# Reordering the three-term split matmuls, moving their waits into the first product of each step, separating the packed tail product, and shortening the PE warm-up

A Trainium2 kernel in raw Bass, reviewed for correctness before it was run.

## The reference

~~~python
import numpy as np
import jax
import jax.numpy as jnp
def _softmax(x, axis=-1):
    return jax.nn.softmax(x, axis=axis)
def _gelu(x):
    return jax.nn.gelu(x, approximate=True)
def _silu(x):
    return jax.nn.silu(x)
def _sigmoid(x):
    return jax.nn.sigmoid(x)
def _layernorm(x, axis=-1, eps=1e-05):
    m = jnp.mean(x, axis=axis, keepdims=True)
    v = jnp.var(x, axis=axis, keepdims=True)
    return (x - m) / jnp.sqrt(v + eps)
def _scatter_add(tgt, idx, src, axis=0):
    return tgt.at[idx].add(src)
def _segment_sum(src, seg, n):
    return jax.ops.segment_sum(src, seg, n)
kernel_name = 'mk_adj_resnorm_d1_adj_r2_5c7c2e'
def setup_inputs(seed: int=0):
    np.random.seed(seed)
    _w = jnp.asarray
    def _rec_inputs():
        import jax
        import jax.numpy as jnp
        _gk = jax.random.key(seed)
        x = 7.22e-05 + 1 * jax.random.normal(jax.random.fold_in(_gk, 1), (1354, 512), jnp.float32)
        _a = jax.random.bernoulli(jax.random.fold_in(_gk, 2), 0.0014771, (1354, 1354))
        _a = jnp.logical_or(_a, jnp.swapaxes(_a, -1, -2))
        _a = jnp.logical_or(_a, jnp.eye(1354, dtype=bool))
        _af = _a.astype(jnp.float32)
        _d = jnp.maximum(_af.sum(-1), 1.0) ** (-0.5)
        _af = _af * _d[..., :, None] * _d[..., None, :]
        adj = _af
        return (x, adj)
    x, adj = _rec_inputs()
    def _L0_gnn_setup():
        import jax, jax.numpy as jnp
        import numpy as np
        N = 4096
        D = 512
        def adjacent_mat(adj):
            adj = adj + jnp.eye(adj.shape[0], dtype=adj.dtype)
            deg = jnp.sum(adj, axis=1)
            dinv = jnp.where(deg > 0, deg ** (-0.5), 0.0).astype(adj.dtype)
            return dinv[:, None] * adj * dinv[None, :]
        key = jax.random.key(seed)
        k1, k2 = jax.random.split(key)
        x = jax.random.normal(k1, (N, D), dtype=jnp.float32)
        Coefficient2 = 1e-08 * jnp.ones((N, N), dtype=jnp.float32)
        A = jax.random.uniform(k2, (N, N), dtype=jnp.float32)
        return {'x': x, 'Coefficient2': Coefficient2, 'A': A}
    _L0_gnn_all = _L0_gnn_setup()
    _L0_gnn_in = {k: v for k, v in _L0_gnn_all.items() if k in ()}
    del _L0_gnn_all
    return {'x': x, 'adj': adj}
def reference(x, adj):
    import jax
    import jax.numpy as jnp
    def _L0_gnn_ref(x, Coefficient2, A):
        import jax, jax.numpy as jnp
        import numpy as np
        N = 4096
        D = 512
        def adjacent_mat(adj):
            adj = adj + jnp.eye(adj.shape[0], dtype=adj.dtype)
            deg = jnp.sum(adj, axis=1)
            dinv = jnp.where(deg > 0, deg ** (-0.5), 0.0).astype(adj.dtype)
            return dinv[:, None] * adj * dinv[None, :]
        A_c = jax.lax.stop_gradient(A)
        adj = adjacent_mat((A_c + A_c.T) * 0.5)
        y = Coefficient2 @ adj
        y = y @ x
        return y
    x = _layernorm(x + _L0_gnn_ref(x, adj, adj), axis=-1)
    return x
_drawn_inputs = setup_inputs
def setup_inputs(seed=0):
    import zlib
    import numpy as np
    out = dict(_drawn_inputs(seed))
    spreads = {}
    factors = {}
    for name, (base, spread) in spreads.items():
        noise = np.random.default_rng([zlib.crc32(name.encode()), seed]).standard_normal(out[name].shape)
        drawn = base * np.exp(spread * noise) if base else spread * noise
        out[name] = jnp.asarray(drawn.astype(out[name].dtype))
    for name, factor in factors.items():
        out[name] = (out[name] * factor).astype(out[name].dtype)
    return out
~~~

## The kernel before

This version passed the check below.

~~~python
import concourse.bass as bass
from concourse import mybir
from contextlib import ExitStack
def gcn_residual_layernorm_kernel(nc: bass.Bass, x: bass.AP, adj: bass.AP, out: bass.AP):
    fp32 = mybir.dt.float32
    f32r = mybir.dt.float32r
    ALU = mybir.AluOpType
    ACT = mybir.ActivationFunctionType
    P = 128
    N, D = x.shape
    NT = (N + P - 1) // P
    TAIL = N - (NT - 1) * P
    FULL = NT - 1
    G1 = 6
    G2 = NT - G1
    SW = G1 * P
    NBANK = 8
    TRB = (6, 7)
    NSPLIT = 4
    NX = 4
    EPS = 1e-5
    WARM, WARM2 = 5, 8
    S_AHEAD = 3
    AHEAD = 2
    BIG = 1e38
    TR = 4
    DUP1 = 48
    DUP2 = TAIL - DUP1
    PASS2 = [*range(FULL - 1), FULL, FULL - 1]
    ACC2 = [FULL, *range(G1, FULL)]
    U_ORDER = [*range(G1), *ACC2]
    def rows(t):
        return TAIL if t == NT - 1 else P
    def bank2(m):
        return (7, 0, 1, 2, 6)[m - G1]
    BANK3 = (3, 4)
    LAST3 = (5, 6)
    chunks = []
    chunks_after = []
    rowchunks_after = []
    for k in range(NT):
        cuts = sorted({*range(k, NT, TR)} if k else {*range(0, G1, TR), *range(G1, NT, TR)}) + [NT]
        for i0, i1 in zip(cuts, cuts[1:]):
            chunks.append(("row", k, i0, i1))
        rowchunks_after.append(len(chunks))
        for i in range(k + 1, NT, TR):
            chunks.append(("col", k, i, min(i + TR, NT)))
        chunks_after.append(len(chunks))
    def step_chunks(k):
        return range(chunks_after[k - 1] if k else 0, chunks_after[k])
    N1, N2 = NT, 2 * NT
    NN = N2 + 2 * NT
    HALVES = ((0, G1), (G1, NT))
    X_USES = [len(range(s, NT, NX)) for s in range(NX)]
    def at_split(i, h):
        return i * 2 + (N2 + h)
    def at_slot(e, h):
        return (N2 + 2 * e + h) % NSPLIT
    ctx = ExitStack()
    with ctx:
        def sb(name, shape, dt=fp32):
            return ctx.enter_context(nc.sbuf_tensor(name, shape, dt))
        def sem(name):
            return ctx.enter_context(nc.semaphore(name))
        A = sb("A", [P, NT, N])
        S = sb("S", [P, 2, N])
        AT = sb("AT", [P, NT, N])
        w_hi = sb("w_hi", [P, NSPLIT, SW], f32r)
        w_lo = sb("w_lo", [P, NSPLIT, SW], f32r)
        v_hi = sb("v_hi", [P, NT, D], f32r)
        v_lo = sb("v_lo", [P, NT, D], f32r)
        v_x = sb("v_x", [P, D], f32r)
        xs = sb("xs", [P, NX, D])
        ident = sb("ident", [P, P])
        ident2 = sb("ident2", [P, P])
        sums = sb("sums", [P, NT, 2])
        deg = sb("deg", [P, NT])
        positive = sb("positive", [P, NT])
        power = sb("power", [P, NT])
        dinv = sb("dinv", [P, NT])
        dinvh = sb("dinvh", [P, NT])
        mhalf = sb("mhalf", [P, 1])
        stats = sb("stats", [P, 2, 6])
        mv = sb("mv", [P, 2, 2])
        veps = sb("veps", [P, 2])
        rstd = sb("rstd", [P, 2])
        bank = [ctx.enter_context(nc.psum_tensor(f"bank{b}", [P, 512], fp32)) for b in range(NBANK)]
        strip_here = [sem(f"strip_here{k}") for k in range(NT)]
        first_here = [sem(f"first_here{j}") for j in range(4)]
        tail_here = sem("tail_here")
        warm_done = sem("warm_done")
        kept = sem("kept")
        deg_done = sem("deg_done")
        x_here = [sem(f"x_here{s}") for s in range(NX)]
        consts = sem("consts")
        fills = sem("fills")
        tr_done = sem("tr_done")
        tr_out = sem("tr_out")
        diag_done = sem("diag_done")
        s_done = sem("s_done")
        mask_done = sem("mask_done")
        pow_done = sem("pow_done")
        dinv_done = sem("dinv_done")
        hi_done = sem("hi_done")
        lo_done = sem("lo_done")
        z_hi = sem("z_hi")
        z_lo = sem("z_lo")
        mm_done = sem("mm_done")
        acc_done = sem("acc_done")
        dinvh_done = sem("dinvh_done")
        u_raw = sem("u_raw")
        u_hi = sem("u_hi")
        u_lo = sem("u_lo")
        z_packed = sem("z_packed")
        u_packed = sem("u_packed")
        s_packed = sem("s_packed")
        at_packed = [sem(f"at_packed{j}") for j in range(2)]
        res_done = sem("res_done")
        half_done = sem("half_done")
        st_done = sem("st_done")
        ag_done = sem("ag_done")
        ve_done = sem("ve_done")
        rs_done = sem("rs_done")
        ln_done = sem("ln_done")
        out_done = [sem(f"out_done{e}") for e in range(2)]
        block = ctx.enter_context(nc.Block())
        def wait_acc(eng, m):
            if m == G1 - 1:
                eng.wait_ge(mm_done, N1)
            elif m == ACC2[-1]:
                eng.wait_ge(mm_done, N2)
            else:
                eng.wait_ge(acc_done, m + 1 if m < G1 else G1 + ACC2.index(m))
        @block.sync
        def _(sp):
            def load_x(k):
                if k >= NX:
                    sp.wait_ge(z_hi, k - NX + 1)
                    sp.wait_ge(z_lo, k - NX + 1)
                sp.dma_start(xs[:rows(k), k % NX, :], x[k * P:k * P + rows(k), :]).then_inc(x_here[k % NX], 16)
            def load_residual(i, e, p):
                sp.dma_start(xs[:p, e, :], x[bass.ds(i * P, p), :]).then_inc(x_here[e], 16)
            def blocks(t0, t1):
                return A[:, t0:t1, 0:P], adj[t0 * P:t1 * P, 0:P].rearrange("(t p) c -> p t c", p=P)
            sp.dma_start(*blocks(0, TR)).then_inc(first_here[0], 16)
            sp.dma_start(*blocks(TR, G1)).then_inc(first_here[1], 16)
            sp.dma_start(A[:, 0, P:SW], adj[0:P, P:SW]).then_inc(first_here[1], 16)
            sp.dma_start(*blocks(G1, FULL)).then_inc(first_here[2], 16)
            sp.dma_start(A[0:64, FULL, 0:P], adj[FULL * P:FULL * P + 64, 0:P]).then_inc(first_here[3], 16)
            sp.dma_start(A[64:TAIL, FULL, 0:P], adj[FULL * P + 64:N, 0:P]).then_inc(first_here[3], 16)
            sp.dma_start(A[:, 0, SW:N], adj[0:P, SW:N]).then_inc(first_here[3], 16)
            load_x(0)
            for k in range(1, NT):
                r, c = k * P, (k + 1) * P
                if k == 1:
                    sp.dma_start(A[0:64, FULL, P:N], adj[FULL * P:FULL * P + 64, P:N]).then_inc(tail_here, 16)
                    sp.dma_start(A[64:TAIL, FULL, P:N], adj[FULL * P + 64:N, P:N]).then_inc(tail_here, 16)
                if k < FULL:
                    sp.dma_start(A[:, k, r:N], adj[r:c, r:N]).then_inc(strip_here[k], 16)
                if k + 1 < FULL:
                    sp.dma_start(A[:, k + 1:FULL, r:c],
                                 adj[c:FULL * P, r:c].rearrange("(t p) c -> p t c", p=P)).then_inc(strip_here[k], 16)
                load_x(k)
            for e in range(2):
                k = (X_USES[e] - 1) * NX + e
                sp.wait_ge(z_hi, k + 1)
                sp.wait_ge(z_lo, k + 1)
                load_residual(e, e, P)
            def words(ap):
                return ap.bitcast(fp32)
            def pack_v(done):
                sp.dma_start(words(v_hi[TAIL:TAIL + DUP1, FULL, :]), words(v_lo[0:DUP1, FULL, :])).then_inc(done, 16)
                sp.dma_start(words(v_x[TAIL:TAIL + DUP2, :]), words(v_lo[DUP1:TAIL, FULL, :])).then_inc(done, 16)
                sp.dma_start(words(v_x[0:64, :]), words(v_hi[0:64, FULL, :])).then_inc(done, 16)
                sp.dma_start(words(v_x[64:TAIL, :]), words(v_hi[64:TAIL, FULL, :])).then_inc(done, 16)
            def pack_w(n, s, c0, c1, done):
                sp.wait_ge(hi_done, n + 1)
                sp.wait_ge(lo_done, n + 1)
                sp.dma_start(words(w_hi[TAIL:TAIL + DUP1, s, c0:c1]), words(w_hi[0:DUP1, s, c0:c1])).then_inc(done, 16)
                sp.dma_start(words(w_lo[TAIL:TAIL + DUP2, s, c0:c1]), words(w_hi[DUP1:TAIL, s, c0:c1])).then_inc(done, 16)
            def pack_at(i, e, m):
                c = (FULL - G1) * m
                pack_w(at_split(i, 1), at_slot(e, 1), c, c + m, at_packed[e])
            def store(i, e, p):
                sp.wait_ge(ln_done, i + 1)
                sp.dma_start(out[bass.ds(i * P, p), :], xs[:p, e, :]).then_inc(out_done[e], 16)
            def refill(i, e, p):
                sp.wait_ge(out_done[e], i * 8 - 8 * e)
                load_residual(i, e, p)
            sp.wait_ge(z_lo, NT)
            pack_v(z_packed)
            n = N1 + PASS2.index(FULL)
            pack_w(n, n % NSPLIT, 0, N - SW, s_packed)
            sp.wait_ge(mm_done, N2 - 1)
            sp.wait_ge(u_lo, G1 + 1)
            pack_v(u_packed)
            pack_at(0, 0, P)
            with sp.Fori(0, FULL - 3, 2) as i:
                for e in range(2):
                    pack_at(i + (e + 1), 1 - e, P)
                    store(i + e, e, P)
                    refill(i + (e + 2), e, P)
            pack_at(FULL - 1, 1, P)
            pack_at(FULL, 0, TAIL)
            store(FULL - 2, 0, P)
            refill(FULL, 0, TAIL)
            store(FULL - 1, 1, P)
            store(FULL, 0, TAIL)
            sp.wait_ge(out_done[0], 16 * ((NT + 1) // 2))
            sp.wait_ge(out_done[1], 16 * (NT // 2))
        @block.gpsimd
        def _(pool):
            nc.gpsimd.memset(ident[:], 0.0).then_inc(fills, 1)
            nc.gpsimd.memset(ident2[:], 0.0).then_inc(fills, 1)
            pool.wait_ge(fills, 2)
            nc.gpsimd.affine_select(out=ident[:], in_=ident[:], compare_op=ALU.not_equal, fill=1.0, base=0,
                                    pattern=[[-1, P]], channel_multiplier=1).then_inc(consts, 1)
            nc.gpsimd.affine_select(out=ident2[:], in_=ident2[:], compare_op=ALU.not_equal, fill=2.0, base=0,
                                    pattern=[[-1, P]], channel_multiplier=1).then_inc(consts, 1)
            nc.gpsimd.memset(mhalf[:], -0.5).then_inc(consts, 1)
            pool.wait_ge(consts, 3)
            nc.gpsimd.memset(AT[64:P, FULL, :], 0.0).then_inc(consts, 1)
            pool.wait_ge(consts, 4)
            for k in range(NT):
                p, r = rows(k), k * P
                pool.wait_ge(tr_done, (chunks_after[k - 1] if k else 0) + 1)
                nc.gpsimd.tensor_tensor(A[:p, k, r:r + p], A[:p, k, r:r + p], ident2[:p, :p],
                                        ALU.add).then_inc(diag_done, 1)
                pool.wait_ge(deg_done, k + 1)
                nc.gpsimd.tensor_tensor(power[:p, k:k + 1], deg[:p, k:k + 1], mhalf[:p, :],
                                        ALU.pow).then_inc(pow_done, 1)
            def root(i, e, p):
                pool.wait_ge(ve_done, i + 1)
                nc.gpsimd.tensor_tensor(rstd[:p, e:e + 1], veps[:p, e:e + 1], mhalf[:p, :],
                                        ALU.pow).then_inc(rs_done, 1)
            with pool.Fori(0, FULL - 1, 2) as i:
                for e in range(2):
                    root(i + e, e, P)
            root(FULL, 0, TAIL)
        def split_source(n):
            if n < N1:
                return S[:rows(n), n % 2, 0:SW], rows(n), SW
            k = PASS2[n - N1]
            return A[:rows(k), k, SW:N], rows(k), N - SW
        def slot(w, n):
            src, p, width = split_source(n)
            return w[:p, n % NSPLIT, 0:width]
        def at_source(i, h, m):
            k0, k1 = HALVES[h]
            return AT[:, k0:k1, bass.ds(i * P, m)]
        def at_part(w, e, h, m):
            k0, k1 = HALVES[h]
            return w[:, at_slot(e, h), 0:(k1 - k0) * m].rearrange("p (k c) -> p k c", c=m)
        @block.scalar
        def _(act):
            def hi(n):
                if n < N1:
                    act.wait_ge(s_done, 2 * n + 1)
                else:
                    act.wait_ge(kept, PASS2[n - N1] + 1)
                if n >= NSPLIT:
                    act.wait_ge(mm_done, n - NSPLIT + 1)
                nc.scalar.activation(slot(w_hi, n), split_source(n)[0], ACT.Copy).then_inc(hi_done, 1)
            def at_hi(i, e, h, m):
                act.wait_ge(mm_done, at_split(i, h) - (NSPLIT - 1))
                nc.scalar.activation(at_part(w_hi, e, h, m), at_source(i, h, m), ACT.Copy).then_inc(hi_done, 1)
            def u_high(m):
                act.wait_ge(mm_done, N1 + PASS2.index(m) + 1)
                if m < G1:
                    act.wait_ge(u_raw, m + 1)
                    nc.scalar.activation(v_hi[:, m, :], A[:, m, 0:D], ACT.Copy).then_inc(u_hi, 1)
                else:
                    p = rows(m)
                    wait_acc(act, m)
                    nc.scalar.activation(v_hi[:p, m, :], bank[bank2(m)][:p, :], ACT.Copy,
                                         scale=dinvh[:p, m:m + 1]).then_inc(u_hi, 1)
            def evacuate(c):
                kind, k, i0, i1 = chunks[c]
                act.wait_ge(tr_done, c + 1)
                src = bank[TRB[c % 2]]
                if kind == "row":
                    w = min(i1 * P, N) - i0 * P
                    nc.scalar.activation(AT[:rows(k), k, i0 * P:i0 * P + w], src[:rows(k), 0:w],
                                         ACT.Copy).then_inc(tr_out, 1)
                    return
                full = min(i1, FULL)
                if full > i0:
                    ins = nc.scalar.activation(AT[:, i0:full, k * P:(k + 1) * P],
                                               src[:, 0:(full - i0) * P].rearrange("p (t c) -> p t c", c=P),
                                               ACT.Copy)
                if i1 == NT:
                    ins = nc.scalar.activation(AT[:TAIL, FULL, k * P:(k + 1) * P],
                                               src[:TAIL, (FULL - i0) * P:(NT - i0) * P], ACT.Copy)
                ins.then_inc(tr_out, 1)
            def keep(k):
                act.wait_ge(s_done, 2 * k + 2)
                nc.scalar.activation(A[:rows(k), k, SW:N], S[:rows(k), k % 2, SW:N], ACT.Copy).then_inc(kept, 1)
            act.wait_ge(consts, 4)
            nc.scalar.activation(AT[:, 0, 0:1], ident[:, 0:1], ACT.Copy).then_inc(warm_done, 1)
            act.wait_ge(warm_done, 1)
            for k in range(NT):
                cols = range(rowchunks_after[k], chunks_after[k])
                if k <= S_AHEAD:
                    for c in range(chunks_after[k - 1] if k else 0, rowchunks_after[k]):
                        evacuate(c)
                    if k:
                        keep(k - 1)
                for c in cols[:1 if k else 0]:
                    evacuate(c)
                hi(k)
                for c in cols[1 if k else 0:]:
                    evacuate(c)
                if S_AHEAD <= k < NT - 1:
                    for c in range(chunks_after[k], rowchunks_after[k + 1]):
                        evacuate(c)
                p = rows(k)
                act.wait_ge(dinv_done, k + 1)
                act.wait_ge(x_here[k % NX], 16 * (k // NX + 1))
                nc.scalar.activation(v_hi[:p, k, :], xs[:p, k % NX, :], ACT.Copy,
                                     scale=dinv[:p, k:k + 1]).then_inc(z_hi, 1)
                if k >= S_AHEAD:
                    keep(k)
            for n in range(N1, N1 + 3):
                hi(n)
            act.wait_ge(dinvh_done, NT)
            for m in range(G1):
                wait_acc(act, m)
                nc.scalar.activation(A[:, m, 0:D], bank[m][:, :], ACT.Copy,
                                     scale=dinvh[:, m:m + 1]).then_inc(u_raw, 1)
            hi(N1 + 3)
            for n in range(N1 + 4, N2):
                hi(n)
                if n - N1 - 4 < G1:
                    u_high(n - N1 - 4)
            at_hi(0, 0, 0, P)
            at_hi(0, 0, 1, P)
            at_hi(1, 1, 0, P)
            for m in ACC2:
                u_high(m)
            at_hi(1, 1, 1, P)
            with act.Fori(2, FULL - 1, 2) as i:
                for e in range(2):
                    at_hi(i + e, e, 0, P)
                    at_hi(i + e, e, 1, P)
            at_hi(FULL, 0, 0, TAIL)
            at_hi(FULL, 0, 1, TAIL)
        @block.vector
        def _(dve):
            def lo(n):
                dve.wait_ge(hi_done, n + 1)
                if n >= NSPLIT:
                    dve.wait_ge(mm_done, n - NSPLIT + 1)
                nc.vector.tensor_tensor(slot(w_lo, n), split_source(n)[0], slot(w_hi, n).bitcast(fp32),
                                        ALU.subtract).then_inc(lo_done, 1)
            def at_lo(i, e, h, m):
                dve.wait_ge(hi_done, at_split(i, h) + 1)
                dve.wait_ge(mm_done, at_split(i, h) - (NSPLIT - 1))
                nc.vector.tensor_tensor(at_part(w_lo, e, h, m), at_source(i, h, m),
                                        at_part(w_hi, e, h, m).bitcast(fp32), ALU.subtract).then_inc(lo_done, 1)
            def u_low(m):
                p = rows(m)
                dve.wait_ge(u_hi, U_ORDER.index(m) + 1)
                if m < G1:
                    nc.vector.tensor_tensor(v_lo[:, m, :], A[:, m, 0:D], v_hi[:, m, :].bitcast(fp32),
                                            ALU.subtract).then_inc(u_lo, 1)
                else:
                    nc.vector.scalar_tensor_tensor(v_lo[:p, m, :], bank[bank2(m)][:p, :], dinvh[:p, m:m + 1],
                                                   v_hi[:p, m, :].bitcast(fp32), ALU.mult,
                                                   ALU.subtract).then_inc(u_lo, 1)
            def add_residual(i, e, p, b, h=0, c0=0, c1=D):
                nc.vector.tensor_tensor(xs[:p, e, c0:c1], bank[b][:p, c0:c1], xs[:p, e, c0:c1],
                                        ALU.add).then_inc(res_done, 1)
                dve.wait_ge(res_done, i + (h + 1))
                nc.vector.bn_stats(stats[:p, (e + h) % 2, :], xs[:p, e, c0:c1]).then_inc(st_done, 1)
            def normalise(i, e, p, st):
                nc.vector.bn_aggr(mv[:p, e, :], st).then_inc(ag_done, 1)
                dve.wait_ge(ag_done, i + 1)
                nc.vector.tensor_scalar(veps[:p, e:e + 1], mv[:p, e, 1:2], EPS, None, ALU.add).then_inc(ve_done, 1)
                dve.wait_ge(rs_done, i + 1)
                nc.vector.tensor_scalar(xs[:p, e, :], xs[:p, e, :], mv[:p, e, 0:1], rstd[:p, e:e + 1],
                                        ALU.subtract, ALU.mult).then_inc(ln_done, 1)
            def residual(i, e):
                dve.wait_ge(x_here[e], i * 8 + (16 * (X_USES[e] + 1) - 8 * e))
                dve.wait_ge(mm_done, at_split(i, 1) + 1)
                add_residual(i, e, P, BANK3[e])
                dve.wait_ge(st_done, i + 1)
            def finish_last():
                dve.wait_ge(x_here[0], 16 * (X_USES[0] + FULL // 2 + 1))
                for h in range(2):
                    dve.wait_ge(half_done, h + 1)
                    add_residual(FULL, 0, TAIL, LAST3[h], h, h * D // 2, (h + 1) * D // 2)
                dve.wait_ge(st_done, FULL + 2)
                normalise(FULL, 0, TAIL, stats[:TAIL, :, :])
            def form_s(k):
                p = rows(k)
                if k >= 2:
                    dve.wait_ge(kept, k - 1)
                for h, (c0, c1) in enumerate(((0, SW), (SW, N))):
                    if k == 0:
                        dve.wait_ge(tr_out, 2 if h == 0 else rowchunks_after[0])
                    else:
                        dve.wait_ge(tr_out, rowchunks_after[k])
                    dve.wait_ge(diag_done, k + 1)
                    if k == 0:
                        dve.wait_ge(first_here[1 + 2 * h], 32 + 16 * h)
                    nc.vector.scalar_tensor_tensor(S[:p, k % 2, c0:c1], A[:p, k, c0:c1], 1.0, AT[:p, k, c0:c1],
                                                   ALU.mult, ALU.add,
                                                   accum_out=sums[:p, k, h:h + 1]).then_inc(s_done, 1)
            for k in range(NT):
                p = rows(k)
                if k <= S_AHEAD:
                    form_s(k)
                dve.wait_ge(s_done, 2 * k + 2)
                nc.vector.tensor_scalar(deg[:p, k:k + 1], sums[:p, k, 0:1], sums[:p, k, 1:2], 0.5, ALU.add,
                                        ALU.mult).then_inc(deg_done, 1)
                dve.wait_ge(deg_done, k + 1)
                nc.vector.tensor_scalar(positive[:p, k:k + 1], deg[:p, k:k + 1], 0.0, None,
                                        ALU.is_gt).then_inc(mask_done, 1)
                if k >= 2:
                    lo(k)
                dve.wait_ge(pow_done, k + 1)
                dve.wait_ge(mask_done, k + 1)
                nc.vector.tensor_scalar(dinv[:p, k:k + 1], power[:p, k:k + 1], BIG, positive[:p, k:k + 1],
                                        ALU.min, ALU.mult).then_inc(dinv_done, 1)
                if k < 2:
                    lo(k)
                if S_AHEAD <= k < NT - 1:
                    form_s(k + 1)
                dve.wait_ge(z_hi, k + 1)
                nc.vector.scalar_tensor_tensor(v_lo[:p, k, :], xs[:p, k % NX, :], dinv[:p, k:k + 1],
                                               v_hi[:p, k, :].bitcast(fp32), ALU.mult, ALU.subtract).then_inc(z_lo, 1)
                nc.vector.tensor_scalar(dinvh[:p, k:k + 1], dinv[:p, k:k + 1], 0.5, None,
                                        ALU.mult).then_inc(dinvh_done, 1)
            dve.wait_ge(dinvh_done, NT)
            for n in range(N1, N1 + 4):
                lo(n)
            for n in range(N1 + 4, N2):
                lo(n)
                if n - N1 - 4 < G1:
                    u_low(n - N1 - 4)
            at_lo(0, 0, 0, P)
            at_lo(0, 0, 1, P)
            at_lo(1, 1, 0, P)
            for m in ACC2:
                u_low(m)
            at_lo(1, 1, 1, P)
            with dve.Fori(2, FULL - 1, 2) as i:
                for e in range(2):
                    at_lo(i + e, e, 0, P)
                    residual(i + (e - 2), e)
                    at_lo(i + e, e, 1, P)
                    normalise(i + (e - 2), e, P, stats[:, e, :])
            at_lo(FULL, 0, 0, TAIL)
            residual(FULL - 2, 0)
            at_lo(FULL, 0, 1, TAIL)
            normalise(FULL - 2, 0, P, stats[:, 0, :])
            residual(FULL - 1, 1)
            normalise(FULL - 1, 1, P, stats[:, 1, :])
            finish_last()
        @block.tensor
        def _(pe):
            def transposes(c):
                kind, k, i0, i1 = chunks[c]
                if c >= 2:
                    pe.wait_ge(tr_out, c - 1)
                dst = bank[TRB[c % 2]]
                for i in range(i0, i1):
                    at = (i - i0) * P
                    if kind == "row":
                        src, p, w = A[:rows(i), i, k * P:k * P + rows(k)], rows(k), rows(i)
                    else:
                        src, p, w = A[:rows(k), k, i * P:i * P + rows(i)], rows(i), rows(k)
                    last = nc.tensor.transpose(dst[:p, at:at + w], src, ident[:w, :w])
                last.then_inc(tr_done, 1)
            def product(s, dst, col, k, first, last, packed, c0=0, c1=D):
                p, m = rows(k), dst.shape[0]
                v_high, v_low, v_extra = v_hi[:, k, c0:c1], v_lo[:, k, c0:c1], v_x[:, c0:c1]
                hi = w_hi[:p, s, col:col + m]
                lo = w_lo[:p, s, col:col + m]
                if packed:
                    nc.tensor.matmul(dst, w_hi[:p + DUP1, s, col:col + m], v_high[:p + DUP1],
                                     start=first, stop=False)
                    return nc.tensor.matmul(dst, w_lo[:p + DUP2, s, col:col + m], v_extra[:p + DUP2],
                                            start=False, stop=last)
                nc.tensor.matmul(dst, lo, v_high[:p], start=first, stop=False)
                nc.tensor.matmul(dst, hi, v_low[:p], start=False, stop=False)
                return nc.tensor.matmul(dst, hi, v_high[:p], start=False, stop=last)
            def next_transposes():
                c = pending.pop(0)
                k = chunks[c][1]
                if c == chunks_after[k - 1]:
                    pe.wait_ge(strip_here[k], 32 if k + 1 < FULL else 16) if k < FULL else None
                    if k == 1:
                        pe.wait_ge(tail_here, 32)
                transposes(c)
            pe.wait_ge(consts, 1)
            def warm_up(n):
                for _ in range(n):
                    nc.tensor.matmul(bank[0][:, 0:P], ident[:, :], ident[:, :], start=True, stop=True)
            warm_up(WARM)
            for c in step_chunks(0):
                if c == 0:
                    pe.wait_ge(first_here[0], 16)
                elif c == 1:
                    pe.wait_ge(first_here[1], 32)
                elif c == 2:
                    pe.wait_ge(first_here[2], 16)
                elif c == 3:
                    pe.wait_ge(first_here[3], 48)
                transposes(c)
            pending = list(range(chunks_after[0], len(chunks)))
            warm_up(WARM2)
            for k in range(NT):
                if k == 1:
                    next_transposes()
                    next_transposes()
                pe.wait_ge(hi_done, k + 1)
                pe.wait_ge(lo_done, k + 1)
                pe.wait_ge(z_hi, k + 1)
                pe.wait_ge(z_lo, k + 1)
                for m in range(G1):
                    for _ in range((0, 2, 1, 1, 1, 1)[m] if k == 0 else 1):
                        if pending and chunks[pending[0]][1] <= k + (AHEAD if k else 1):
                            next_transposes()
                    ins = product(k % NSPLIT, bank[m][:, :], m * P, k, k == 0, k == NT - 1, False)
                    if k == NT - 1 and m < G1 - 1:
                        ins.then_inc(acc_done, 1)
                ins.then_inc(mm_done, 1)
            for n in range(N1, N2):
                k = PASS2[n - N1]
                pe.wait_ge(hi_done, n + 1)
                pe.wait_ge(lo_done, n + 1)
                if k == FULL:
                    pe.wait_ge(z_packed, 64)
                    pe.wait_ge(s_packed, 32)
                for m in ACC2:
                    if n == N1:
                        if bank2(m) in TRB:
                            pe.wait_ge(tr_out, len(chunks))
                        else:
                            pe.wait_ge(u_raw, bank2(m) + 1)
                    ins = product(n % NSPLIT, bank[bank2(m)][:rows(m), :], (m - G1) * P, k, n == N1, n == N2 - 1,
                                  k == FULL)
                    if n == N2 - 1 and m != ACC2[-1]:
                        ins.then_inc(acc_done, 1)
                ins.then_inc(mm_done, 1)
            def at_products(i, e):
                for h, (k0, k1) in enumerate(HALVES):
                    pe.wait_ge(hi_done, at_split(i, h) + 1)
                    pe.wait_ge(lo_done, at_split(i, h) + 1)
                    if h == 0 and isinstance(i, int):
                        pe.wait_ge(u_raw, BANK3[e] + 1)
                    elif h == 0:
                        pe.wait_ge(res_done, i - 1)
                    for k in range(k0, k1):
                        if isinstance(i, int) and i == 0 and k < FULL:
                            pe.wait_ge(u_lo, U_ORDER.index(k) + 1)
                        if k == FULL:
                            pe.wait_ge(u_packed, 64)
                            pe.wait_ge(at_packed[e], i * 16 + (32 - 16 * e))
                        ins = product(at_slot(e, h), bank[BANK3[e]][:, :], (k - k0) * P, k, k == 0, k == FULL,
                                      k == FULL)
                    ins.then_inc(mm_done, 1)
            at_products(0, 0)
            at_products(1, 1)
            with pe.Fori(2, FULL - 1, 2) as i:
                for e in range(2):
                    at_products(i + e, e)
            pe.wait_ge(hi_done, NN)
            pe.wait_ge(lo_done, NN)
            pe.wait_ge(at_packed[0], 16 * FULL + 32)
            for g in range(2):
                pe.wait_ge(u_raw, G1) if g == 0 else pe.wait_ge(u_lo, NT)
                for k in range(NT):
                    h = int(k >= G1)
                    c0, c1 = g * D // 2, (g + 1) * D // 2
                    ins = product(at_slot(0, h), bank[LAST3[g]][:TAIL, c0:c1], (k - HALVES[h][0]) * TAIL, k,
                                  k == 0, k == FULL, k == FULL, c0, c1)
                ins.then_inc(half_done, 1)
_INS = ["x", "adj"]
def kernel(**inputs):
    import numpy as _np
    import concourse.bacc as _bacc
    from concourse import mybir as _mybir
    from concourse.bass_utils import run_bass_kernel_spmd as _run
    nc = _bacc.Bacc("TRN2", target_bir_lowering=False, num_devices=1)
    arrays, args = {}, []
    for name in _INS:
        a = _np.ascontiguousarray(inputs[name])
        arrays[f"in_{name}"] = a
        args.append(nc.dram_tensor(f"in_{name}", a.shape, _mybir.dt.from_np(a.dtype), kind="ExternalInput").ap())
    shape = inputs["x"].shape
    args.append(nc.dram_tensor("out", shape, _mybir.dt.from_np(_np.dtype("float32")), kind="ExternalOutput").ap())
    gcn_residual_layernorm_kernel(nc, *args)
    r = _run(nc, [arrays], core_ids=[0])
    return r.results[0]["out"]
~~~

## The change

The change lets TensorE start each first-pass step sooner. The high-by-high term is issued as soon as `hi_done` and `z_hi` allow, and the waits for `lo_done` and `z_lo` move down to the matmuls that need them. The duplicated-row tail matmuls become their own `packed_product`, so the ordinary product no longer carries a packed branch. Redundant waits on `u_packed` are dropped after the first output tile, and the second warm-up burst shrinks from 8 to 6 matmuls.

~~~diff
--- before.py
+++ after.py
@@ -18,9 +18,9 @@
     TRB = (6, 7)
     NSPLIT = 4
     NX = 4
     EPS = 1e-5
-    WARM, WARM2 = 5, 8
+    WARM, WARM2 = 5, 6
     S_AHEAD = 3
     AHEAD = 2
     BIG = 1e38
     TR = 4
@@ -471,21 +471,25 @@
                     else:
                         src, p, w = A[:rows(k), k, i * P:i * P + rows(i)], rows(i), rows(k)
                     last = nc.tensor.transpose(dst[:p, at:at + w], src, ident[:w, :w])
                 last.then_inc(tr_done, 1)
-            def product(s, dst, col, k, first, last, packed, c0=0, c1=D):
+            def product(s, dst, col, k, first, last, step=0, c0=0, c1=D):
                 p, m = rows(k), dst.shape[0]
-                v_high, v_low, v_extra = v_hi[:, k, c0:c1], v_lo[:, k, c0:c1], v_x[:, c0:c1]
-                hi = w_hi[:p, s, col:col + m]
-                lo = w_lo[:p, s, col:col + m]
-                if packed:
-                    nc.tensor.matmul(dst, w_hi[:p + DUP1, s, col:col + m], v_high[:p + DUP1],
-                                     start=first, stop=False)
-                    return nc.tensor.matmul(dst, w_lo[:p + DUP2, s, col:col + m], v_extra[:p + DUP2],
-                                            start=False, stop=last)
-                nc.tensor.matmul(dst, lo, v_high[:p], start=first, stop=False)
-                nc.tensor.matmul(dst, hi, v_low[:p], start=False, stop=False)
-                return nc.tensor.matmul(dst, hi, v_high[:p], start=False, stop=last)
+                hi, lo = w_hi[:p, s, col:col + m], w_lo[:p, s, col:col + m]
+                if step:
+                    pe.wait_ge(hi_done, step)
+                    pe.wait_ge(z_hi, step)
+                nc.tensor.matmul(dst, hi, v_hi[:p, k, c0:c1], start=first, stop=False)
+                if step:
+                    pe.wait_ge(lo_done, step)
+                nc.tensor.matmul(dst, lo, v_hi[:p, k, c0:c1], start=False, stop=False)
+                if step:
+                    pe.wait_ge(z_lo, step)
+                return nc.tensor.matmul(dst, hi, v_lo[:p, k, c0:c1], start=False, stop=last)
+            def packed_product(s, dst, col, first, last, c0=0, c1=D):
+                p1, p2, m = TAIL + DUP1, TAIL + DUP2, dst.shape[0]
+                nc.tensor.matmul(dst, w_hi[:p1, s, col:col + m], v_hi[:p1, FULL, c0:c1], start=first, stop=False)
+                return nc.tensor.matmul(dst, w_lo[:p2, s, col:col + m], v_x[:p2, c0:c1], start=False, stop=last)
             def next_transposes():
                 c = pending.pop(0)
                 k = chunks[c][1]
                 if c == chunks_after[k - 1]:
@@ -513,17 +517,13 @@
             for k in range(NT):
                 if k == 1:
                     next_transposes()
                     next_transposes()
-                pe.wait_ge(hi_done, k + 1)
-                pe.wait_ge(lo_done, k + 1)
-                pe.wait_ge(z_hi, k + 1)
-                pe.wait_ge(z_lo, k + 1)
                 for m in range(G1):
                     for _ in range((0, 2, 1, 1, 1, 1)[m] if k == 0 else 1):
                         if pending and chunks[pending[0]][1] <= k + (AHEAD if k else 1):
                             next_transposes()
-                    ins = product(k % NSPLIT, bank[m][:, :], m * P, k, k == 0, k == NT - 1, False)
+                    ins = product(k % NSPLIT, bank[m][:, :], m * P, k, k == 0, k == NT - 1, k + 1 if m == 0 else 0)
                     if k == NT - 1 and m < G1 - 1:
                         ins.then_inc(acc_done, 1)
                 ins.then_inc(mm_done, 1)
             for n in range(N1, N2):
@@ -538,10 +538,13 @@
                         if bank2(m) in TRB:
                             pe.wait_ge(tr_out, len(chunks))
                         else:
                             pe.wait_ge(u_raw, bank2(m) + 1)
-                    ins = product(n % NSPLIT, bank[bank2(m)][:rows(m), :], (m - G1) * P, k, n == N1, n == N2 - 1,
-                                  k == FULL)
+                    dst, col = bank[bank2(m)][:rows(m), :], (m - G1) * P
+                    if k == FULL:
+                        ins = packed_product(n % NSPLIT, dst, col, False, False)
+                    else:
+                        ins = product(n % NSPLIT, dst, col, k, n == N1, n == N2 - 1)
                     if n == N2 - 1 and m != ACC2[-1]:
                         ins.then_inc(acc_done, 1)
                 ins.then_inc(mm_done, 1)
             def at_products(i, e):
@@ -551,16 +554,17 @@
                     if h == 0 and isinstance(i, int):
                         pe.wait_ge(u_raw, BANK3[e] + 1)
                     elif h == 0:
                         pe.wait_ge(res_done, i - 1)
-                    for k in range(k0, k1):
-                        if isinstance(i, int) and i == 0 and k < FULL:
+                    for k in range(k0, min(k1, FULL)):
+                        if isinstance(i, int) and i == 0:
                             pe.wait_ge(u_lo, U_ORDER.index(k) + 1)
-                        if k == FULL:
+                        ins = product(at_slot(e, h), bank[BANK3[e]][:, :], (k - k0) * P, k, k == 0, False)
+                    if k1 == NT:
+                        if isinstance(i, int) and i == 0:
                             pe.wait_ge(u_packed, 64)
-                            pe.wait_ge(at_packed[e], i * 16 + (32 - 16 * e))
-                        ins = product(at_slot(e, h), bank[BANK3[e]][:, :], (k - k0) * P, k, k == 0, k == FULL,
-                                      k == FULL)
+                        pe.wait_ge(at_packed[e], i * 16 + (32 - 16 * e))
+                        ins = packed_product(at_slot(e, h), bank[BANK3[e]][:, :], (FULL - k0) * P, False, True)
                     ins.then_inc(mm_done, 1)
             at_products(0, 0)
             at_products(1, 1)
             with pe.Fori(2, FULL - 1, 2) as i:
@@ -570,13 +574,14 @@
             pe.wait_ge(lo_done, NN)
             pe.wait_ge(at_packed[0], 16 * FULL + 32)
             for g in range(2):
                 pe.wait_ge(u_raw, G1) if g == 0 else pe.wait_ge(u_lo, NT)
-                for k in range(NT):
-                    h = int(k >= G1)
-                    c0, c1 = g * D // 2, (g + 1) * D // 2
-                    ins = product(at_slot(0, h), bank[LAST3[g]][:TAIL, c0:c1], (k - HALVES[h][0]) * TAIL, k,
-                                  k == 0, k == FULL, k == FULL, c0, c1)
+                c0, c1 = g * D // 2, (g + 1) * D // 2
+                dst = bank[LAST3[g]][:TAIL, c0:c1]
+                for h, (k0, k1) in enumerate(HALVES):
+                    for k in range(k0, min(k1, FULL)):
+                        product(at_slot(0, h), dst, (k - k0) * TAIL, k, k == 0, False, 0, c0, c1)
+                ins = packed_product(at_slot(0, 1), dst, (FULL - G1) * TAIL, False, True, c0, c1)
                 ins.then_inc(half_done, 1)
 _INS = ["x", "adj"]
 def kernel(**inputs):
     import numpy as _np
~~~

## The check

The check is the build for the chip, then a run in the instruction-level simulator with its race detector on. The run must end, and the outputs must be finite and agree with the reference within bounds. The ways it can end:

A. it passes
B. a data race: two accesses to the same memory (SBUF, PSUM or DRAM) that nothing orders, a PSUM bank conflict among them
C. a semaphore race: a wait that different increments can meet, or an increment or clear that is not ordered with a wait and can change what the wait sees
D. deadlock or hang: instructions wait on each other for ever, whether the build finds the cycle, the simulator stops, or the run times out
E. NaN or inf turns up in an output or on the way
F. wrong values: finite, but they differ from the reference by more than the check allows
G. a read of memory that was never written or still holds another tile's data, or an access out of bounds
H. the build refuses the kernel: no space, an operand or instruction that the hardware rules do not allow, or a check of the builder such as low-precision accumulation
I. the chip stops the program with an error

## The review, before the run

Sizes: N=1354, NT=11, FULL=10, TAIL=74, DUP1=48, DUP2=26, N1=11, N2=22, and 40 transpose chunks.

**First-pass operand waits.** At m=0, `product` gets `step=k+1`.
- It waits `hi_done` and `z_hi` before hi·v_hi, `lo_done` before lo·v_hi, and `z_lo` before hi·v_lo.
- Every operand is waited for before its first read. Products m=1..5 follow in PE order, so they are covered.
- `k + 1 if m == 0 else 0` parses as intended and is never 0 at m=0.
- `start=first` sits on the first matmul issued and `stop=last` on the third. The third is returned, so `acc_done` and `mm_done` still fire after all reads of the slot.

**Transposes now ahead of the step's waits (least trusted place).** At m=0, `next_transposes()` runs before the step's operand waits. Two things could break.
- *Race.* The transposes have their own guards: `pe.wait_ge(tr_out, c - 1)` for banks 6/7, and `strip_here`/`tail_here` for A. `keep(k)` overwrites A only after ACT has evacuated that row's column chunks. Pool's diagonal add waits on `tr_done`. None of these used the moved waits.
- *Deadlock.* The chunks now ahead of the waits are 15, 21, 26, 30, 33, 35, 37 and 39, for k=1..8.
  - Chunk 15 needs chunk 13 evacuated, which ACT does after z(1).
  - Chunk 21 needs 19, after z(2). Chunk 26 needs 24, after `keep(3)`.
  - Chunk 30 needs 28, after hi(4), which wants `mm_done` ≥ 1.
  - Chunk 33 needs 31, after hi(5), which wants 2. Chunk 35 needs 33, after hi(6), which wants 3.
  - Chunk 37 needs 35, after hi(7), which wants 4. Chunk 39 needs 37, after hi(8), which wants 5.
  - At step k, PE has already posted `mm_done`=k, so each is met. DVE's `lo(n)` has the same `n - NSPLIT + 1` condition, and `form_s` waits on evacuations, the diagonal, `kept` (from k=2) and, at k=0, the first loads.
  - SP's strip k+2 sits behind `load_x(k+1)`, which needs `z_lo` ≥ k-2. That is independent of PE's current product. No cycle.

**Second pass.** `PASS2` puts FULL at n=20, neither first nor last, so `packed_product(..., False, False)` matches the old flags. k=9 at n=21 closes each group with `stop`. The waits `z_packed` ≥ 64 (four DMAs) and `s_packed` ≥ 32 (two DMAs) remain.

**Packed operands.** The stationary row counts are 122 and 100, against `v_hi[:122, FULL]` and `v_x[:100]`, the same slices as before. SP's `pack_v` and `pack_w` fill the duplicated rows 74..121 and 74..99, and `pack_v` also fills rows 0..73 of `v_x`.

**Third pass.**
- h=0 covers k=0..5, and h=1 covers 6..9 followed by the packed tail at column 4·128=512, within SW=768.
- `ins` is the last matmul in both halves, so `mm_done` rises twice per tile, as before.
- The `u_packed` wait remains for i=0; later tiles follow on the same in-order engine, and `u_packed` data is written only once.
- `at_packed[e]` rises 32 per tile, matching `i * 16 + (32 - 16 * e)`: 32, 64, and so on.

**Last tile.** Positional arguments `0, c0, c1` land on `step, c0, c1`. The packed column is 4·74=296, equal to SP's `(FULL - G1) * m`. Slots `at_slot(0,0)`=2 and `at_slot(0,1)`=3 match n=42 and 43 modulo 4. The `at_packed[0]` target is 16·10+32=192, six tiles of 32.

**Buffer reuse.** `hi(n)` and `lo(n)` overwrite slots only after `mm_done` ≥ n-3. `u_high` overwrites `v_hi[m]` only after the second-pass step for m. `pack_v(u_packed)` waits `mm_done` ≥ 21, after the packed step. All are unchanged and still valid.

**PSUM and numerics.** Each accumulation group keeps its own bank, and its first matmul has `start`, which the Trainium skill's PSUM page requires. Warm-up writes bank 0, which k=0, m=0 restarts. The three terms are the same and only their fp32 summation order differs, which is negligible ahead of the layernorm.

Chances: A 93%, B 2%, C 1%, D 2%, E 0.3%, F 0.7%, G 0.4%, H 0.5%, I 0.1%.

Forecast: A

## The result

The version passed the check.

## Which parts matter

Each of these was run through the same check:

- the change without its part at lines 517 to 520 (from `pe.wait_ge(hi_done, k + 1)`) of the kernel before: passed the check
- the change without its part at lines 555 to 578 (from `for k in range(k0, k1):`) of the kernel before: passed the check

## Why

The version passed the check. Both leave-out runs also passed, so neither tested part is needed to pass the check, and neither hides a fault in the rest that the check finds. The reasons below come from the code.

**Operands of the first pass.** The four waits that stood ahead of each step now sit in `product`, in front of the matmul that needs them. At m=0, `k + 1 if m == 0 else 0` gives 1 to 11. `hi_done` and `z_hi` precede hi·v_hi, `lo_done` precedes lo·v_hi, and `z_lo` precedes hi·v_lo. Products m=1 to 5 follow in TensorE's order and read the same slot and the same `v_hi` and `v_lo` rows. With `k` in place of `k + 1`, step 0 would skip every wait and later steps would ask for one increment too few (not run).

The run that kept the four old waits had them in addition to the new ones inside `product`, and it passed too. The kernel before passed with the old position alone, and the full change passed with the new one alone. No run removed the waits inside `product`.

**Release of buffers.** The last matmul now reads `v_lo`, and it is the one `product` returns, so `acc_done` and `mm_done` still follow every read. ACT reuses slots on `act.wait_ge(mm_done, n - NSPLIT + 1)`. Returning an earlier matmul would release the slot too soon (not run).

**Transposes ahead of the waits.** At m=0, `next_transposes()` now runs before the step's operand waits.
- Its accesses keep their own guards: `pe.wait_ge(tr_out, c - 1)` for banks 6 and 7, and `strip_here` and `tail_here` for the loaded data.
- The chunks moved ahead are 15, 21, 26, 30, 33, 35, 37 and 39, for k=1 to 8.
- From k=4 their evacuations lie behind hi(4) to hi(8), which ask for `mm_done` of 1 to 5. TensorE has already posted 4 to 8.
- For k=1 to 3 the evacuations lie behind ACT work that needs no unfinished TensorE step. No cycle closes.

A transpose whose evacuation lay behind an activation waiting for the current step's `mm_done` would hang (not run), but in the old order as well, since these transposes already stood ahead of the step's first product.

**Packed tail.** `packed_product` reads rows 0 to 121 and 0 to 99, the rows the old branch read.
- In the second pass, FULL is at n=20, between the first step n=11 and the last n=21, so `False, False` matches the old flags.
- In the third pass, the packed product comes last in each tile, with `stop`, and carries `mm_done` or `half_done`.
- Its waits on `at_packed[e]` are 32, 64, and so on, and each tile adds 32.
- `u_packed` is waited for only at tile 0. Later tiles follow on the same engine, and that data is packed once.

**What the second leave-out run covers.** It restored the old third-pass loops against the new signature. Read from the code, `k == FULL` then lands in `step`. The tail is computed as three unpacked terms, behind inner waits for `True`, which are met long before.

It passed because the outer waits on `hi_done`, `lo_done` and `u_packed` still order the operands, and rows 0 to 73 of `w_lo` and `v_lo` hold the true low parts. It therefore shows that the unpacked tail agrees too. Only the full change and the other leave-out run exercise the third pass's calls of `packed_product`.

**Not settled.** The shorter warm-up was not reverted alone. It writes only `bank[0]`, which the first product restarts with `start=first`. No run shows a gain in time or the margin of the numerical comparison.

## On a chip

A simulator pass does not show whether a second warm-up burst of six matmuls suffices for TensorE's clock: the Trainium skill's page "TensorE: Matmul & The Clock Gate" makes the warm-up a matter of about 3.4 µs of activity in a free-running window, not of a matmul count. That affects speed, not the ordering, which rests on semaphores in the code. Nothing shown compares the chip's results for the reordered float32r terms with the simulator's.

## The review in hindsight

The forecast of a pass was right. The deciding step was under "Transposes now ahead of the step's waits". The review listed the eight chunks that moved, found the evacuation each needs, and compared the `mm_done` that ACT asks for with what TensorE has already posted: "At step k, PE has already posted `mm_done`=k, so each is met." That answered the question of a hang. A shorter argument exists: the old order already needed the same evacuations before the step's first product, and the waits that moved post nothing, so the move adds no new cycle. Checking that the returned matmul is still the last reader closed the reuse risk. The counts 32, 64 and 192 closed the `at_packed` waits.

A small gap is that it confirmed the positional arguments of the new calls, "`0, c0, c1` land on `step, c0, c1`", without remarking that the seventh parameter had changed meaning from a flag to a count. A stale call site would be accepted silently there. All call sites in this version were updated, so the verdict does not suffer.

## What to carry to other kernels

When waits move closer to their uses, list what now runs ahead of them, then check that each such instruction has its own guards and that no engine it depends on is waiting for the current step. When the order of terms in a group changes, check that the first issued carries `start` and the last issued carries the completion increment. When a parameter changes from a flag to a semaphore count, inspect every call: a leftover boolean can become a wait that is met at once, and the third-pass leave-out run passed with such calls because outer waits ordered the data and the unpacked operands were valid.
